# Two-layer graph network: neighbour aggregation, then masked four-head attention

A Trainium2 kernel in raw Bass, and a series of changes to it. Each change is traced through the code, then its result is given.

Layer 0 turns the adjacency matrix into a byte mask kept in SBUF and leaves its node features and projections in DRAM scratch. Layer 1 walks 16 groups, one per head and strip of 1024 rows, each in 16 steps of k taken as eight pairs. ScalarE and VectorE write sign bytes into the ring sgn, VectorE masks them and derives the ring pos, and TensorE multiplies both rings with val into eight PSUM banks. ScalarE (read_minus) and VectorE (read_plus) scale and join the two sums in total, after which the group is normalised, passed through the exponential, added to x1 and stored by SP. Counting semaphores order every ring slot, bank and buffer across the engines.

## The inputs

The reference program's inputs, by name, type and shape:

~~~text
x: float32 [4096, 256]
adj: int32 [4096, 4096]
L0_gnn_W_self: float32 [256, 256]
L0_gnn_b_self: float32 [256]
L0_gnn_W_nb: float32 [256, 256]
L0_gnn_b_nb: float32 [256]
L0_gnn_W_comb: float32 [512, 256]
L0_gnn_b_comb: float32 [256]
L1_gnn_W: float32 [256, 256]
L1_gnn_a_l: float32 [4, 64]
L1_gnn_a_r: float32 [4, 64]
~~~

## The kernel

This version passes the check below. Parts that the changes do not touch are left out, as marked.

~~~python
from contextlib import ExitStack
import concourse.bass as bass
from concourse import mybir
F32 = mybir.dt.float32
F16 = mybir.dt.float16
BF16 = mybir.dt.bfloat16
F8 = mybir.dt.float8e4
I32 = mybir.dt.int32
I8 = mybir.dt.int8
U8 = mybir.dt.uint8
U16 = mybir.dt.uint16
ALU = mybir.AluOpType
ACT = mybir.ActivationFunctionType
AX_X = mybir.AxisListType.X
P = 128
N = 4096
D = 256
H = 4
DK = D // H
NK = N // (2 * P)
NT = 2 * NK
ONE = 0xB8
SIGN_BITS = 0x80808080 - (1 << 32)
TWO_BITS = 0x40404040
WSCALE = 256.0
GSCALE = 16.0
VSCALE = 256.0
EPS = 1e-5
SLOPE = 0.2
DV = DK + 1
STRIP = 1024
NS = N // STRIP
NJ = STRIP // P
NG = H * NS
VBLK = 2 * DV
CH = 4
NCH = NK // CH
NQ = NK // 2
ZR = 8
PR = 8
def build(nc, x, adj, W_self, b_self, W_nb, b_nb, W_comb, b_comb, W, a_l, a_r, out):
    own_d = nc.dram_tensor("own_scratch", (NK, P, 2 * D), F32, kind="Internal").ap()
    x1_d = nc.dram_tensor("x1_scratch", (NT, P, D), F32, kind="Internal").ap()
    wh_d = nc.dram_tensor("wh_scratch", (NT, P, D), F32, kind="Internal").ap()
    s_d = nc.dram_tensor("s_scratch", (NG, STRIP), F32, kind="Internal").ap()
    s0_d = nc.dram_tensor("s0_scratch", (1, STRIP), F32, kind="Internal").ap()
    with ExitStack() as ctx:
        mask = ctx.enter_context(nc.sbuf_tensor("mask", [P, NK, N], U16))
        sr = ctx.enter_context(nc.sbuf_tensor("sr", [P, NT, 2 * H], F32))
        diag = ctx.enter_context(nc.sbuf_tensor("diag", [P, 2 * P], U16))
        ident = ctx.enter_context(nc.sbuf_tensor("ident", [P, P], F32))
        mask32 = mask[:, :, :].bitcast(I32)
        layer0(nc, x, adj, W_self, b_self, W_nb, b_nb, W_comb, b_comb, W, a_l, a_r,
               own_d, x1_d, wh_d, s0_d, mask, mask32, sr, diag, ident)
        layer1(nc, x1_d, wh_d, s_d, s0_d, mask32, sr, ident, out)
def layer0(nc, x, adj, W_self, b_self, W_nb, b_nb, W_comb, b_comb, W, a_l, a_r,
# ... lines 57 to 59 left out
    HALF = N // 2
    HK = NK // 2
    NP2 = NK // 2
    E1 = D + 2 * H
    with ExitStack() as ctx:
        def sb(name, shape, dt):
            return ctx.enter_context(nc.sbuf_tensor(name, shape, dt))
        def psum(name, shape, dt):
            return ctx.enter_context(nc.psum_tensor(name, shape, dt))
        def sem(name):
            return ctx.enter_context(nc.semaphore(name))
        def early(k, at, n):
            return mask[:, k, N // 2 + 2 * at:N // 2 + 2 * (at + n)].bitcast(F32)
# ... lines 73 to 122 left out
        ps_hT = [ps_h, ps_w]
        waits_passed = sem("waits_passed")
        weights_in = sem("weights_in")
        zeroed = sem("zeroed")
# ... lines 127 to 175 left out
        def _(sp):
            sp.dma_start(xin[:, 0, :], x_v[0]).then_inc(x_in[0], 16)
            for i, w in enumerate((W_self, W_nb)):
                sp.dma_start(w_in[i], w.rearrange("(c p) d -> p c d", p=P)).then_inc(weights_in, 16)
            sp.dma_start(wc, W_comb.rearrange("(c p) d -> p c d", p=P)).then_inc(weights_in, 16)
            sp.dma_start(xin[:, 1, :], x_v[1]).then_inc(x_in[1], 16)
            with nc.allow_non_contiguous_dma(reason="bias vectors as columns, 256 elements each"):
                for i, b in enumerate((b_self, b_nb)):
                    sp.dma_start(bcol[:, 2 * i:2 * i + 2], b.rearrange("(c p) -> p c", p=P)
                                 ).then_inc(weights_in, 16)
            sp.dma_start(w_raw[:, :, 0:D], W.rearrange("(c p) d -> p c d", p=P)).then_inc(weights_in, 16)
            sp.dma_start(bcomb, b_comb.rearrange("(a d) -> a d", a=1).partition_broadcast(P)
                         .rearrange("p a d -> p (a d)")).then_inc(weights_in, 16)
            for i, a in enumerate((a_l, a_r)):
                sp.dma_start(abc[:, i, :], a.rearrange("(o h) d -> o (h d)", o=1).partition_broadcast(P)
                             .rearrange("p a d -> p (a d)")).then_inc(weights_in, 16)
            def rows(k, e):
                for f in range(2):
                    if not (isinstance(k, int) and k == 0 and e == 0):
                        sp.wait_ge(bits_ready, (k * 2 + e) * 2 - 1 + f)
                    sp.dma_start(stage[:, f, :],
                                 adj_v[bass.ds(k, 1), :, e * N + f * HALF:e * N + (f + 1) * HALF]
                                 .rearrange("o p m -> p (o m)")).then_inc(stage_in[f], 16)
            rows(0, 0)
            with sp.Fori(0, NP2 - 1) as i:
                for b in range(2):
                    sp.wait_ge(h_ready, i * 2 + b + 1)
                    sp.dma_start(xin[:, b, :], x_v[bass.ds(i * 2 + (b + 2), 1)].rearrange("o p d -> p (o d)")
                                 ).then_inc(x_in[b], 16)
            rows(0, 1)
            with sp.Fori(1, NK) as k:
                for e in range(2):
                    rows(k, e)
            sp.wait_ge(sr_ready, NJ)
            with nc.allow_non_contiguous_dma("s is turned from a column into a row"):
                sp.dma_start(s0_d.rearrange("o (j p) -> p (o j)", p=P),
                             sr[:, 0:NJ, 0:1].rearrange("p j o -> p (j o)")).then_inc(late_out, 16)
            sp.wait_ge(wh_ready, NT)
            sp.dma_start(wh_d[NT - 1], wh[:, 1, :]).then_inc(late_out, 16)
            sp.wait_ge(late_out, 32)
        @block.gpsimd
        def _(pool):
# ... lines 218 to 237 left out
            def keep(k, e):
                for f in range(2):
                    pool.wait_ge(words_copied, (k * 2 + e) * 2 + (f + 1))
                    hold(pool, waits_passed)
                    nc.gpsimd.tensor_copy(
                        mask32[:, f * HK:(f + 1) * HK, bass.ds((k * 2 + e) * (P // 2), P // 2)],
                        mT[:, e, f * HK * P:(f + 1) * HK * P].bitcast(I32).rearrange("p (k n) -> p k n", k=HK)
                    ).then_inc(kept, 1)
            def row(k, e):
                for dst, src in ((xt, x_v), (own, own_d)):
                    pool.dma_start(dst[:, e, :], src[bass.ds(k, 1), :, e * D:(e + 1) * D]
                                   .rearrange("o p d -> p (o d)")).then_inc(row_in[e], 16)
            def store_x1(k, e):
                pool.wait_ge(x1m_ready, k * 2 + (e + 1))
                pool.dma_start(x1_d[bass.ds(k * 2 + e, 1)].rearrange("o p d -> p (o d)"), x1[:, e, :]
                               ).then_inc(x1_out[e], 16)
            def store_wh(t, e):
                pool.wait_ge(wh_ready, t + 1)
                pool.dma_start(wh_d[bass.ds(t, 1)].rearrange("o p d -> p (o d)"), wh[:, e, :]
                               ).then_inc(wh_out[e], 16)
# ... lines 258 to 285 left out
        def _(pe):
            pe.wait_ge(weights_in, 16 * 9)
            pe.wait_ge(consts, 4)
            for i in range(2):
                for c in range(2):
                    for q in range(2):
                        last = nc.tensor.transpose(ps_t32[i][:, (q * 2 + c) * P:(q * 2 + c + 1) * P],
                                                   w_in[i][:, c, q * P:(q + 1) * P], ident[:, :])
                last.then_inc(wT_ready, 1)
            for c in range(2):
                for i in range(2):
                    if c == 0:
                        pe.wait_ge(wT_copied, i + 1)
                    for q in range(2):
                        last = nc.tensor.matmul(ps_mm[c][:, i * D:(i + 1) * D],
                                                wT[i][:, q, c * P:(c + 1) * P], wc[:, 2 * i + q, :],
                                                start=(i == 0 and q == 0), stop=(q == 1),
                                                skip_group_check=True)
                last.then_inc(wmm_ready, 1)
            pe.wait_ge(bwide_ready, 1)
            for q in range(4):
                last = nc.tensor.matmul(ps_t32[0][:, 0:D], bwide[:, q, :], wc[:, q, :],
                                        start=(q == 0), stop=(q == 3))
            last.then_inc(wmm_ready, 1)
            def transposes(k, b):
                pe.wait_ge(h_ready, k + 1)
                pe.wait_ge(hT_copied, k + 1)
                for q in range(4):
                    last = nc.tensor.transpose(ps_hT[b][:, q * P:(q + 1) * P],
                                               h[:, b, q * P:(q + 1) * P], ident[:, :])
                last.then_inc(hT_ready, 1)
            def products(k, b, e):
                if e == 0:
                    pe.wait_ge(hT_copied, k + 3)
                    pe.wait_ge(mm_free, 2 * k + 2)
                for c in range(2):
                    for hp, wp in ((0, 0), (0, 1), (1, 0)):
                        last = nc.tensor.matmul(ps_mm[2 * b + e][:, :],
                                                hT[hp][:, b, (2 * e + c) * P:(2 * e + c + 1) * P],
                                                ab[wp][:, c, :], start=(c == 0 and hp + wp == 0),
                                                stop=(c == 1 and hp == 1))
                last.then_inc(mm_ready, 1)
            transposes(0, 0)
            transposes(1, 1)
# ... lines 330 to 339 left out
            def words(t, e):
                for f in range(2):
                    pe.wait_ge(bits_ready, t * 2 + (f + 1))
                    if not isinstance(t, int) or t >= 1:
                        pe.wait_ge(words_copied, t * 2 + (f - 1))
                    w = bits[:, f, :].bitcast(BF16)
                    for q in range(HK):
                        last = nc.tensor.transpose(ps_t[f][:, q * P:(q + 1) * P], w[:, q * P:(q + 1) * P],
                                                   identb[:, :])
                    last.then_inc(words_ready, 1)
            def sums(t, e, f):
                if f == 0:
                    pe.wait_ge(words_copied, t * 2 + 2)
                    if not isinstance(t, int) or t >= 2:
                        pe.wait_ge(x1_ready, t - 1)
                    hold(pe, waits_passed)
                m = mT[:, e, :].bitcast(F8).rearrange("p (k n b) -> p k b n", k=NK, b=2)
                for kk in range(f * HK, (f + 1) * HK):
# ... lines 358 to 360 left out
                if f == 1:
                    last.then_inc(agg_ready, 1)
            def turn_h1(t, e):
                pe.wait_ge(h1_ready, t + 1)
                if not isinstance(t, int) or t >= 1:
                    pe.wait_ge(h1T_copied, t)
                for c in range(2):
                    last = nc.tensor.transpose(ps_h[:, c * P:(c + 1) * P], h1[:, e, c * P:(c + 1) * P], ident[:, :])
                last.then_inc(h1T_ready, 1)
            def wh_product(t, e):
                pe.wait_ge(h1T_copied, t + 1)
                if not isinstance(t, int) or t >= 1:
                    pe.wait_ge(sr_ready, t)
                for c in range(2):
                    for hp, wp in ((0, 0), (0, 1), (1, 0)):
                        last = nc.tensor.matmul(ps_w[:, 0:E1], h1T[:, e, hp, c * P:(c + 1) * P],
                                                wext[:, wp, c, :], start=(c == 0 and hp + wp == 0),
                                                stop=(c == 1 and hp == 1))
                last.then_inc(wh_mm_ready, 1)
            def tile(t, e, first=False, final=False):
                sums(t, e, 0)
                if not final:
                    words(t + 1, 1 - e)
                if not first:
                    turn_h1(t - 1, 1 - e)
                sums(t, e, 1)
                if not first:
                    wh_product(t - 1, 1 - e)
# ... lines 389 to 401 left out
        def _(act):
            act.wait_ge(consts, 4)
            def stds(k):
                act.wait_ge(var_ready, k + 1)
                nc.scalar.activation(std, mv[:, :, 1], ACT.Sqrt, bias=eps[:, 0:1]).then_inc(std_ready, 1)
            def norm(k, b):
                act.wait_ge(norm_ready, k + 1)
                if not isinstance(k, int) or k >= 2:
                    act.wait_ge(hT_ready, k - 1)
                for e in range(2):
                    last = nc.scalar.activation(h[:, b, e * D:(e + 1) * D], xin[:, b, e * D:(e + 1) * D], ACT.Relu,
                                                bias=shift[:, e:e + 1], scale=rstd[:, e:e + 1])
                last.then_inc(h_ready, 1)
            def high_hT(k, b):
                act.wait_ge(hT_ready, k + 1)
                nc.scalar.activation(hT[0][:, b, :], ps_hT[b][:, :], ACT.Copy).then_inc(hT_high, 1)
            def highs(k, b):
                for e in range(2):
                    act.wait_ge(mm_ready, k * 2 + (e + 1))
                    nc.scalar.activation(g[:, bass.ds(k * 2 + e, 1), 0:D], ps_mm[2 * b + e][:, D:2 * D].unsqueeze(1),
                                         ACT.Copy, scale=GSCALE / WSCALE).then_inc(high_ready, 1)
# ... lines 423 to 445 left out
            def degrees(t):
                for f in range(2):
                    if not isinstance(t, int) or t or f:
                        act.wait_ge(deg_ready, t * 2 + f)
                    act.wait_ge(bits_ready, t * 2 + (f + 1))
                    nc.scalar.activation(junk[:, :], bits[:, f, :], ACT.Copy,
                                         accum_out=degp[:, bass.ds(t, 1), f:f + 1].rearrange("p o f -> p (o f)")
                                         ).then_inc(deg_ready, 1)
            def norm1(t, e):
                act.wait_ge(var1_ready, t + 1)
                nc.scalar.activation(std1[:, :], mv1[:, 1:2], ACT.Sqrt, bias=eps[:, 0:1]).then_inc(std1_ready, 1)
                act.wait_ge(norm1_ready, t + 1)
                if not isinstance(t, int) or t >= 2:
                    act.wait_ge(h1T_ready, t - 1)
                nc.scalar.activation(h1[:, e, :], x1[:, e, :], ACT.Relu, bias=shift1[:, 0:1], scale=rstd1[:, 0:1]
                                     ).then_inc(h1_ready, 1)
                nc.scalar.activation(x1[:, e, :], x1[:, e, :], ACT.Copy, bias=-1.0).then_inc(x1m_ready, 1)
            def high_h1T(t, e):
                act.wait_ge(h1T_ready, t + 1)
                nc.scalar.activation(h1T[:, e, 0, :], ps_h[:, 0:D], ACT.Copy).then_inc(h1T_high, 1)
            def copy_wh(t, e, k):
                act.wait_ge(wh_mm_ready, t + 1)
                if not isinstance(k, int) or k:
                    act.wait_ge(wh_out[e], k * 16)
                nc.scalar.activation(wh[:, e, :], ps_w[:, 0:D], ACT.Copy, scale=VSCALE / WSCALE).then_inc(wh_ready, 1)
                nc.scalar.activation(sr[:, bass.ds(t, 1), :], ps_w[:, D:E1].unsqueeze(1), ACT.Copy,
                                     scale=1.0 / WSCALE).then_inc(sr_ready, 1)
# ... lines 473 to 480 left out
            def two_tiles(k):
                high_h1T(k * 2 - 1, 1)
                degrees(k * 2 + 2)
                copy_wh(k * 2 - 1, 1, k - 1)
                norm1(k * 2, 0)
                high_h1T(k * 2, 0)
                degrees(k * 2 + 3)
                copy_wh(k * 2, 0, k)
                norm1(k * 2 + 1, 1)
# ... lines 490 to 501 left out
        def _(dve):
            dve.sem_inc(hT_copied, 2)
            dve.sem_inc(mm_free, 4)
            def variances(k, b, i):
                dve.wait_ge(x_in[b], (i + 1) * 16)
                for e in range(2):
                    last = nc.vector.bn_stats(stats[:, e, :], xin[:, b, e * D:(e + 1) * D])
                last.then_inc(dve_step, 1)
                dve.wait_ge(dve_step, k * 2 + 1)
                if not isinstance(k, int) or k:
                    dve.wait_ge(h_ready, k)
                hold(dve, waits_passed)
                for e in range(2):
                    last = nc.vector.bn_aggr(mv[:, e, :], stats[:, e, :])
                last.then_inc(var_ready, 1)
            def factors(k):
                dve.wait_ge(std_ready, k + 1)
                nc.vector.reciprocal(rstd, std).then_inc(dve_step, 1)
                dve.wait_ge(dve_step, k * 2 + 2)
                nc.vector.scalar_tensor_tensor(shift, mv[:, :, 0], -1.0, rstd, ALU.mult, ALU.mult
                                               ).then_inc(norm_ready, 1)
            def low_hT(k, b):
                dve.wait_ge(hT_high, k + 1)
                nc.vector.tensor_tensor(hT[1][:, b, :], ps_hT[b][:, :], hT[0][:, b, :], ALU.subtract
                                        ).then_inc(hT_copied, 1)
            def outputs(k, b, i):
                if not isinstance(i, int) or i:
                    dve.wait_ge(own_out[b], i * 16)
                for e in range(2):
                    bank = ps_mm[2 * b + e]
                    dve.wait_ge(high_ready, k * 2 + (e + 1))
                    nc.vector.scalar_tensor_tensor(ownA[:, b, e * D:(e + 1) * D], bank[:, 0:D], 1.0 / WSCALE,
                                                   cbias, ALU.mult, ALU.add).then_inc(own_ready, 1)
                    nc.vector.scalar_tensor_tensor(g[:, bass.ds(k * 2 + e, 1), D:2 * D].rearrange("p o d -> p (o d)"),
                                                   bank[:, D:2 * D], GSCALE / WSCALE,
# ... lines 537 to 559 left out
            dve.wait_ge(wmm_ready, 3)
            nc.vector.tensor_tensor(cbias, ps_t32[0][:, 0:D], bcomb, ALU.add).then_inc(ab_ready, 1)
            low_hT(0, 0)
            dve.wait_ge(ab_high, 3)
# ... lines 564 to 566 left out
            def two_pairs(i):
                for b in range(2):
                    variances(i * 2 + (b + 2), b, i + 1)
                    low_hT(i * 2 + (b + 1), 1 - b)
                    factors(i * 2 + (b + 2))
                    outputs(i * 2 + b, b, i)
# ... lines 573 to 575 left out
            def to_bits(t):
                for f in range(2):
                    dve.wait_ge(stage_in[f], (t + 1) * 16)
                    if not (isinstance(t, int) and t == 0):
                        dve.wait_ge(words_ready, t * 2 + (f - 1))
                        dve.wait_ge(deg_ready, t * 2 + (f - 1))
                    nc.vector.tensor_scalar(bits[:, f, :], stage[:, f, :], 0.0, float(ONE), ALU.is_gt, ALU.mult
                                            ).then_inc(bits_ready, 1)
            def copy_words(t, e):
                for f in range(2):
                    dve.wait_ge(words_ready, t * 2 + (f + 1))
                    if not isinstance(t, int) or t >= 2:
                        if f == 0:
                            dve.wait_ge(agg_ready, t - 1)
                        dve.wait_ge(kept, t * 2 + (f - 3))
                    nc.vector.tensor_copy(mT[:, e, f * HK * P:(f + 1) * HK * P], ps_t[f][:, :]
                                          ).then_inc(words_copied, 1)
            def post(t, e, k):
                STEPS = 7
                def link(ins, n):
                    ins.then_inc(post_step, 1)
                    dve.wait_ge(post_step, t * STEPS + n)
# ... lines 598 to 614 left out
                if not isinstance(t, int) or t >= 1:
                    dve.wait_ge(h1_ready, t)
                hold(dve, waits_passed)
                nc.vector.bn_aggr(mv1[:, :], stats1[:, :]).then_inc(var1_ready, 1)
                dve.wait_ge(std1_ready, t + 1)
# ... lines 620 to 622 left out
            def low_h1T(t, e):
                dve.wait_ge(h1T_high, t + 1)
                nc.vector.tensor_tensor(h1T[:, e, 1, :], ps_h[:, 0:D], h1T[:, e, 0, :], ALU.subtract
                                        ).then_inc(h1T_copied, 1)
            def set_self_edges(k):
                dve.wait_ge(kept, k * 4 + 4)
                hold(dve, waits_passed)
                blk = mask32[:, bass.ds(k, 1), bass.ds(k * P, P)].rearrange("p o n -> p (o n)")
                nc.vector.tensor_tensor(blk, blk, diag[:, :].bitcast(I32), ALU.bitwise_or).then_inc(self_edges, 1)
            low_hT(NK - 1, 1)
            to_bits(0)
# ... lines 634 to 660 left out
def layer1(nc, x1_d, wh_d, s_d, s0_d, mask32, sr, ident, out):
    x1_v = x1_d.rearrange("(s j) p (h d) -> s h p j d", j=NJ, h=H)
    wh_v = wh_d.rearrange("t p (h d) -> h p t d", h=H)
    out_v = out.rearrange("(s k p e) (h d) -> s h e p k d", s=NS, p=P, e=2, h=H)
    WS = STRIP // 2
    with ExitStack() as ctx:
        def sb(name, shape, dt):
            return ctx.enter_context(nc.sbuf_tensor(name, shape, dt))
        def sem(name):
            return ctx.enter_context(nc.semaphore(name))
        fac = sb("fac", [P, 4, H, NT], F32)
        rbias = sb("rbias", [P, 2, H, NT], F32)
        srow = sb("srow", [P, 2, STRIP], F32)
        sgn = sb("sgn", [P, ZR, 2 * STRIP], I8)
        pos = sb("pos", [P, PR, WS], I32)
        val = sb("val", [P, NT, 2 * VBLK], F16)
        whx = sb("whx", [P, NT, DV], F32)
        vtmp = sb("vtmp", [P, 2, 2 * CH, DV], F32)
        total = sb("total", [P, NJ, VBLK], F32)
        den = sb("den", [P, 2, NJ], F32)
        y = total[:, :, 0:DK]
        ey = total[:, :, DV:DV + DK]
        x1s = sb("x1s", [P, NJ, DK], F32)
        acc = [ctx.enter_context(nc.psum_tensor(f"acc{j}", [P, 512], F32)) for j in range(NJ)]
        spare = total[:, :, :].rearrange("p j n -> p (j n)")
        def by_head(at):
            return spare[:, at:at + H * NT].rearrange("p (h t) -> p h t", h=H)
        s_c, dr, y_c, bound = (by_head(i * H * NT) for i in range(4))
        ex = spare[:, 4 * H * NT:6 * H * NT].rearrange("p (i h t) -> p i h t", i=2, h=H)
        s_row = spare[:, 6 * H * NT:7 * H * NT]
        rmax = spare[:, 7 * H * NT:7 * H * NT + H]
        rall = spare[:, 7 * H * NT + H:7 * H * NT + 2 * H]
        ps_s = acc[NJ - 1][:, 0:P]
        rmax_ready = sem("rmax_ready")
        rall_ready = sem("rall_ready")
        s_compact = sem("s_compact")
        sT_ready = sem("sT_ready")
        s_row_ready = sem("s_row_ready")
        s_out = sem("s_out")
        rbias_ready = sem("rbias_ready")
        expo_step = sem("expo_step")
        expo_ready = sem("expo_ready")
        fac_ready = sem("fac_ready")
        fac_halved = sem("fac_halved")
        waits_passed = sem("waits_passed3")
        ones_set = sem("ones_set")
        s_in = [sem(f"s_in{i}") for i in range(2)]
        wh_first = [sem(f"wh_first{i}") for i in range(2)]
        wh_in = sem("wh_in")
        x1_in = sem("x1_in")
        act_signs = sem("act_signs")
        dve_signs = sem("dve_signs")
        z_ready = sem("z_ready")
        pos_ready = sem("pos_ready")
        pe_pair = sem("pe_pair")
        pe_bank = sem("pe_bank")
        tmp_ready = sem("tmp_ready")
        hi_ready = sem("hi_ready")
        val_ready = sem("val_ready")
        minus_ready = sem("minus_ready")
        plus_ready = sem("plus_ready")
        num_ready = sem("num_ready")
        den_step = sem("den_step")
        div_ready = sem("div_ready")
        exp_ready = sem("exp_ready")
        add_step = sem("add_step")
        y_ready = sem("y_ready")
        stored = sem("stored")
        block = ctx.enter_context(nc.Block())
        def wait_pair(eng, gr, q):
            if q < 0:
                gr, q = gr - 1, q + NQ
            if gr < 0:
                return
            if q < NQ - 1:
                eng.wait_ge(pe_pair, gr * (NQ - 1) + q + 1)
            else:
                eng.wait_ge(pe_bank, (gr + 1) * NJ)
        @block.sync
        def _(sp):
            def load_s(gr):
                sp.dma_start(srow[:, gr % 2, :], s_d[gr:gr + 1, :].partition_broadcast(P)
                             .rearrange("p o n -> p (o n)")).then_inc(s_in[gr % 2], 16)
            def load_x1(gr):
                if gr:
                    sp.wait_ge(y_ready, gr)
                sp.dma_start(x1s[:, :, :], x1_v[gr % NS, gr // NS]).then_inc(x1_in, 16)
            def load_wh(h):
                sp.wait_ge(tmp_ready, h * NCH * 2)
                sp.dma_start(whx[:, :, 0:DK], wh_v[h]).then_inc(wh_in, 16)
            def store(gr):
                sp.wait_ge(y_ready, gr + 1)
                for e in range(2):
                    sp.dma_start(out_v[gr % NS, gr // NS, e],
                                 total[:, e:NJ:2, 0:DK]).then_inc(stored, 16)
            def next_s(gr):
                sp.wait_ge(act_signs, gr * ASIGN)
                sp.wait_ge(dve_signs, gr * DSIGN)
                load_s(gr + 1)
            sp.dma_start(srow[:, 0, :], s0_d[0:1, :].partition_broadcast(P).rearrange("p o n -> p (o n)")
                         ).then_inc(s_in[0], 16)
            sp.wait_ge(s_row_ready, 1)
            sp.dma_start(s_d.rearrange("g (j p) -> (g j) p", p=P), s_row).then_inc(s_out, 16)
            sp.wait_ge(s_out, 16)
            load_s(1)
            load_x1(0)
            for gr in range(1, NG):
                if gr % NS == 2 and gr // NS < H - 1:
                    load_wh(gr // NS + 1)
                if gr < NG - 1:
                    next_s(gr)
                store(gr - 1)
                load_x1(gr)
            store(NG - 1)
            sp.wait_ge(stored, 32 * NG)
        @block.gpsimd
        def _(pool):
            nc.gpsimd.memset(whx[:, :, DK:DV], VSCALE).then_inc(ones_set, 1)
            pool.wait_ge(rmax_ready, 1)
            nc.gpsimd.partition_all_reduce(rall, rmax, P, bass.bass_isa.ReduceOp.max
                                           ).then_inc(rall_ready, 1)
        @block.tensor
        def _(pe):
            pe.wait_ge(s_compact, 1)
            nc.tensor.transpose(ps_s, s_c.rearrange("p h t -> p (h t)"), ident[:, :]).then_inc(sT_ready, 1)
            pe.wait_ge(s_row_ready, 1)
            def bytes_of(t):
                return t.bitcast(F8).rearrange("p (n b) -> p b n", b=2)
            with pe.Fori(0, NG) as gr:
                for k in range(NK):
                    if k % CH == 0:
                        pe.wait_ge(val_ready, gr // NS * (NCH * 2) + (k // CH + 1) * 2)
                    if k % 2 == 0:
                        pe.wait_ge(pos_ready, gr * NQ + (k // 2 + 1))
                        hold(pe, waits_passed)
                    for j in range(NJ):
                        if k == 0:
                            pe.wait_ge(plus_ready, gr * NJ + (j + 1))
                            hold(pe, waits_passed)
                        for b in range(2):
                            first = k == 0 and b == 0
                            final = k == NK - 1 and b == 1
                            for br, m in enumerate((pos[:, k % PR, :], sgn[:, k % ZR, :].bitcast(I32))):
                                last = nc.tensor.matmul(
                                    acc[j][:, br * VBLK:(br + 1) * VBLK],
                                    bytes_of(m[:, j * (P // 2):(j + 1) * (P // 2)])[:, b, :],
                                    val[:, 2 * k + b, br * VBLK:(br + 1) * VBLK],
                                    start=first and br == 0, stop=final, skip_group_check=True)
                        if k == NK - 1:
                            last.then_inc(pe_bank, 1)
                    if k % 2 == 1 and k < NK - 1:
                        last.then_inc(pe_pair, 1)
        @block.scalar
        def _(act):
            act.wait_ge(sT_ready, 1)
            nc.scalar.activation(s_row, ps_s, ACT.Copy).then_inc(s_row_ready, 1)
            for i, (t0, t1) in enumerate(((0, 2 * CH), (2 * CH, NT))):
                act.dma_start(whx[:, t0:t1, 0:DK], wh_v[0, :, t0:t1, :]).then_inc(wh_first[i], 16)
            act.wait_ge(rbias_ready, 1)
            def signs(gr, q):
                if q == 0:
                    act.wait_ge(s_in[gr % 2], (gr // 2 + 1) * 16)
                wait_pair(act, gr, q - ZR // 2)
                for k in (2 * q, 2 * q + 1):
                    for b in range(2):
                        if not dve_has(k, b):
                            nc.scalar.activation(sign_bytes(sgn, k, b), srow[:, gr % 2, :], ACT.Sign,
                                                 bias=rbias[:, 0, gr // NS, 2 * k + b:2 * k + b + 1]
                                                 ).then_inc(act_signs, 1)
            def highs(h, c):
                if h:
                    wait_pair(act, h * NS - 1, CH // 2 * (c + 1) - 1)
                for br in range(2):
                    act.wait_ge(tmp_ready, (h * NCH + c) * 2 + br + 1)
                    nc.scalar.activation(val[:, 2 * CH * c:2 * CH * (c + 1), br * VBLK:br * VBLK + DV], vtmp[:, br],
                                         ACT.Copy).then_inc(hi_ready, 1)
            def read_minus(gr):
                for j in range(NJ):
                    act.wait_ge(pe_bank, gr * NJ + (j + 1))
                    if j == 0 and gr:
                        act.wait_ge(stored, gr * 32)
                    nc.scalar.activation(total[:, j, :], acc[j][:, VBLK:2 * VBLK], ACT.Copy,
                                         scale=fac_col(fac, 3, gr, j)).then_inc(minus_ready, 1)
            def exps(gr):
                act.wait_ge(div_ready, gr + 1)
                nc.scalar.activation(ey, y, ACT.Exp).then_inc(exp_ready, 1)
            for gr in range(NG):
                for q in range(NQ):
                    if gr == 0 and q == 2:
                        act.wait_ge(expo_ready, 1)
                        nc.scalar.activation(fac[:, 0, :, :], dr, ACT.Exp)
                        nc.scalar.activation(fac[:, 1, :, :], dr, ACT.Exp, scale=SLOPE)
                        nc.scalar.activation(fac[:, 2:4, :, :], ex, ACT.Exp).then_inc(fac_ready, 1)
                        highs(0, 0)
                    signs(gr, q)
                    if gr and q == 1:
                        if gr == 1:
                            act.wait_ge(fac_ready, 1)
                        read_minus(gr - 1)
                    if gr and q == 5:
                        exps(gr - 1)
                    for h, c in rest_at(gr, q):
                        highs(h, c)
            read_minus(NG - 1)
            exps(NG - 1)
        @block.vector
        def _(dve):
            nc.vector.tensor_reduce(rmax, sr[:, :, H:2 * H].rearrange("p t h -> p h t"), AX_X, ALU.max
                                    ).then_inc(rmax_ready, 1)
            nc.vector.tensor_copy(s_c, sr[:, :, 0:H].rearrange("p t h -> p h t")).then_inc(s_compact, 1)
# ... lines 871 to 873 left out
            def exponents():
# ... lines 875 to 877 left out
                r_all = rall.unsqueeze(2).to_broadcast([P, H, NT])
                nc.vector.tensor_tensor(y_c, s_c, r_all, ALU.add).then_inc(expo_step, 1)
                nc.vector.tensor_tensor(dr, rbias[:, 0], r_all, ALU.subtract)
                dve.wait_ge(expo_step, 2)
                nc.vector.scalar_tensor_tensor(bound, y_c, SLOPE, y_c, ALU.mult, ALU.max).then_inc(expo_step, 1)
                dve.wait_ge(expo_step, 3)
                nc.vector.tensor_tensor(ex[:, 0], y_c, bound, ALU.subtract)
                nc.vector.scalar_tensor_tensor(ex[:, 1], y_c, SLOPE, bound, ALU.mult, ALU.subtract
                                               ).then_inc(expo_ready, 1)
            def signs(gr, q):
                if q == NQ:
                    gr, q = gr + 1, 0
                if gr == NG:
                    return
                if q == 0:
                    dve.wait_ge(s_in[gr % 2], (gr // 2 + 1) * 16)
                wait_pair(dve, gr, q - ZR // 2)
                for k in (2 * q, 2 * q + 1):
                    if dve_has(k, 1):
                        nc.vector.tensor_scalar(sign_bytes(sgn, k, 1).bitcast(U8), srow[:, gr % 2, :],
                                                rbias[:, 1, gr // NS, 2 * k + 1:2 * k + 2], 255.0, ALU.is_lt, ALU.mult
                                                ).then_inc(dve_signs, 1)
            def z_of(gr, q):
                dve.wait_ge(dve_signs, gr * DSIGN + sum(dve_has(i, b) for i in range(2 * q + 2) for b in range(2)))
                dve.wait_ge(act_signs, gr * ASIGN + sum(not dve_has(i, b) for i in range(2 * q + 2) for b in range(2)))
                slot = 2 * q % ZR
                sg = sgn[:, slot:slot + 2, :].bitcast(I32)
                nc.vector.scalar_tensor_tensor(sg, sg, SIGN_BITS,
                                               mask32[:, 2 * q:2 * q + 2, gr % NS * WS:(gr % NS + 1) * WS],
                                               ALU.bitwise_xor, ALU.bitwise_and).then_inc(z_ready, 1)
            def pos_of(gr, q):
                dve.wait_ge(z_ready, gr * NQ + q + 1)
                wait_pair(dve, gr, q - PR // 2)
                nc.vector.tensor_scalar(pos[:, 2 * q % PR:2 * q % PR + 2, :],
                                        sgn[:, 2 * q % ZR:2 * q % ZR + 2, :].bitcast(I32), 1, TWO_BITS,
                                        ALU.logical_shift_right, ALU.bitwise_and).then_inc(pos_ready, 1)
            def products(h, c):
                if h:
                    dve.wait_ge(wh_in, h * 16)
                    dve.wait_ge(val_ready, (h * NCH + c) * 2)
                else:
                    dve.wait_ge(wh_first[0 if c == 0 else 1], 16)
                    if c:
                        dve.wait_ge(val_ready, c * 2)
                    else:
                        dve.wait_ge(ones_set, 1)
# ... lines 924 to 929 left out
            def lows(h, c):
                for br in range(2):
                    at = br * VBLK
                    dve.wait_ge(hi_ready, (h * NCH + c) * 2 + br + 1)
                    nc.vector.tensor_tensor(val[:, 2 * CH * c:2 * CH * (c + 1), at + DV:at + VBLK], vtmp[:, br],
                                            val[:, 2 * CH * c:2 * CH * (c + 1), at:at + DV], ALU.subtract
                                            ).then_inc(val_ready, 1)
            def read_plus(gr):
                for j in range(NJ):
                    dve.wait_ge(minus_ready, gr * NJ + (j + 1))
                    nc.vector.scalar_tensor_tensor(total[:, j, :], acc[j][:, 0:VBLK], fac_col(fac, 2, gr, j),
                                                   total[:, j, :], ALU.mult, ALU.add).then_inc(plus_ready, 1)
            def sums(gr):
                dve.wait_ge(plus_ready, (gr + 2) * NJ)
                nc.vector.tensor_tensor(total[:, :, 0:DV], total[:, :, 0:DV], total[:, :, DV:VBLK], ALU.add
                                        ).then_inc(num_ready, 1)
            def denominators(gr):
                dve.wait_ge(num_ready, gr + 1)
                nc.vector.tensor_scalar(den[:, 0, :], total[:, :, DK], 1e-30, None, ALU.max).then_inc(den_step, 1)
                dve.wait_ge(den_step, gr * 2 + 1)
                nc.vector.reciprocal(den[:, 1, :], den[:, 0, :]).then_inc(den_step, 1)
            def divide(gr):
                dve.wait_ge(den_step, gr * 2 + 2)
                nc.vector.tensor_tensor(y, total[:, :, 0:DK],
                                        den[:, 1, :].unsqueeze(2).to_broadcast([P, NJ, DK]), ALU.mult
                                        ).then_inc(div_ready, 1)
            def add_x1(gr):
                dve.wait_ge(exp_ready, gr + 1)
                dve.wait_ge(x1_in, (gr + 1) * 16)
                nc.vector.scalar_tensor_tensor(ey, ey, 1.0, x1s[:, :, :], ALU.min, ALU.add
                                               ).then_inc(add_step, 1)
            def finish(gr):
                dve.wait_ge(add_step, gr + 1)
                nc.vector.scalar_tensor_tensor(y, y, 0.0, ey, ALU.max, ALU.add
                                               ).then_inc(y_ready, 1)
            dve.wait_ge(rbias_ready, 1)
            dve.sem_inc(plus_ready, NJ)
            signs(0, 0)
            for gr in range(NG):
                for q in range(NQ):
                    z_of(gr, q)
                    signs(gr, q + 1)
                    if gr == 0 and q == 0:
                        exponents()
                    if gr == 0 and q == 1:
                        products(0, 0)
                        lows(0, 0)
                        nc.vector.tensor_scalar(fac[:, 2], fac[:, 2], 0.5, None, ALU.mult).then_inc(fac_halved, 1)
                    if gr and q == 1:
                        if gr == 1:
                            dve.wait_ge(fac_halved, 1)
                        read_plus(gr - 1)
                    if gr and q == 2:
                        sums(gr - 1)
                    if gr and q == 3:
                        denominators(gr - 1)
                        divide(gr - 1)
                    if gr and q == 6:
                        add_x1(gr - 1)
                    if gr and q == 7:
                        finish(gr - 1)
                    for h, c in rest_at(gr, q):
# ... lines 992 to 994 left out
                    pos_of(gr, q)
            read_plus(NG - 1)
            sums(NG - 1)
            denominators(NG - 1)
            divide(NG - 1)
            add_x1(NG - 1)
            finish(NG - 1)
def products_at(gr, q):
    if q < 0:
        gr, q = gr - 1, q + NQ
    if gr == 0:
        return {1: ((0, 1),), 2: ((0, 2),), 3: ((0, 3),)}.get(q, ())
    if gr % NS == NS - 1 and 0 < gr < NG - 1:
        return {3: ((gr // NS + 1, 0),), 5: ((gr // NS + 1, 1),), 7: ((gr // NS + 1, 2),)}.get(q, ())
    if gr % NS == 0 and gr > 0:
        return {1: ((gr // NS, 3),)}.get(q, ())
    return ()
def rest_at(gr, q):
    return products_at(gr, q - 1) if gr == 0 else products_at(gr, q - 2)
def hold(eng, waits_passed):
    eng.sem_inc(waits_passed, 1)
def dve_has(k, b):
    return b == 1 and k % 2 == 1
ASIGN = sum(not dve_has(k, b) for k in range(NK) for b in range(2))
DSIGN = NT - ASIGN
def sign_bytes(sgn, k, b):
    return sgn[:, k % ZR, :].rearrange("p (n b) -> p b n", b=2)[:, b, :]
def fac_col(fac, i, gr, j):
    return fac[:, i, :, :].rearrange("p h t -> p (h t)")[:, gr * NJ + j:gr * NJ + j + 1]
_INS = ["x", "adj", "L0_gnn_W_self", "L0_gnn_b_self", "L0_gnn_W_nb", "L0_gnn_b_nb", "L0_gnn_W_comb",
        "L0_gnn_b_comb", "L1_gnn_W", "L1_gnn_a_l", "L1_gnn_a_r"]
def kernel(**inputs):
# ... lines 1027 to 1032 left out
    for name in _INS:
        a = _np.ascontiguousarray(inputs[name])
        arrays[f"in_{name}"] = a
        args.append(nc.dram_tensor(f"in_{name}", a.shape, _mybir.dt.from_np(a.dtype), kind="ExternalInput").ap())
    out = nc.dram_tensor("out", (N, D), F32, kind="ExternalOutput").ap()
# ... lines 1038 to 1041 left out
~~~

## The check

Each version is built for the chip and then run in the instruction-level simulator with its race detector on. The run must end, and the outputs must be finite and agree with the reference within bounds. A version can fail by a data race (a PSUM bank conflict among them), a semaphore race, a deadlock, NaN or inf, wrong values, a read of memory that it has not written, or a refusal by the build. The simulator fills memory that was never written with NaN and refuses most reads of bytes that still belong to an earlier tile.

## Change 1, to the kernel above

~~~diff
--- before.py
+++ after.py
@@ -37,7 +37,7 @@
 NCH = NK // CH
 NQ = NK // 2
 ZR = 8
-PR = 8
+PR = 4
 def build(nc, x, adj, W_self, b_self, W_nb, b_nb, W_comb, b_comb, W, a_l, a_r, out):
     own_d = nc.dram_tensor("own_scratch", (NK, P, 2 * D), F32, kind="Internal").ap()
     x1_d = nc.dram_tensor("x1_scratch", (NT, P, D), F32, kind="Internal").ap()
@@ -678,8 +678,8 @@
         vtmp = sb("vtmp", [P, 2, 2 * CH, DV], F32)
         total = sb("total", [P, NJ, VBLK], F32)
         den = sb("den", [P, 2, NJ], F32)
-        y = total[:, :, 0:DK]
-        ey = total[:, :, DV:DV + DK]
+        y = sb("yout", [P, NJ, DK], F32)
+        ey = sb("ey", [P, NJ, DK], F32)
         x1s = sb("x1s", [P, NJ, DK], F32)
         acc = [ctx.enter_context(nc.psum_tensor(f"acc{j}", [P, 512], F32)) for j in range(NJ)]
         spare = total[:, :, :].rearrange("p j n -> p (j n)")
@@ -704,7 +704,7 @@
         fac_halved = sem("fac_halved")
         waits_passed = sem("waits_passed3")
         ones_set = sem("ones_set")
-        s_in = [sem(f"s_in{i}") for i in range(2)]
+        s_in = sem("s_in")
         wh_first = [sem(f"wh_first{i}") for i in range(2)]
         wh_in = sem("wh_in")
         x1_in = sem("x1_in")
@@ -740,7 +740,7 @@
         def _(sp):
             def load_s(gr):
                 sp.dma_start(srow[:, gr % 2, :], s_d[gr:gr + 1, :].partition_broadcast(P)
-                             .rearrange("p o n -> p (o n)")).then_inc(s_in[gr % 2], 16)
+                             .rearrange("p o n -> p (o n)")).then_inc(s_in, 16)
             def load_x1(gr):
                 if gr:
                     sp.wait_ge(y_ready, gr)
@@ -752,16 +752,18 @@
                 sp.wait_ge(y_ready, gr + 1)
                 for e in range(2):
                     sp.dma_start(out_v[gr % NS, gr // NS, e],
-                                 total[:, e:NJ:2, 0:DK]).then_inc(stored, 16)
+                                 y[:, :, :].rearrange("p (k e) d -> p e k d", e=2)[:, e]).then_inc(stored, 16)
             def next_s(gr):
                 sp.wait_ge(act_signs, gr * ASIGN)
                 sp.wait_ge(dve_signs, gr * DSIGN)
+                sp.wait_ge(s_in, gr * 16)
                 load_s(gr + 1)
             sp.dma_start(srow[:, 0, :], s0_d[0:1, :].partition_broadcast(P).rearrange("p o n -> p (o n)")
-                         ).then_inc(s_in[0], 16)
+                         ).then_inc(s_in, 16)
             sp.wait_ge(s_row_ready, 1)
             sp.dma_start(s_d.rearrange("g (j p) -> (g j) p", p=P), s_row).then_inc(s_out, 16)
             sp.wait_ge(s_out, 16)
+            sp.wait_ge(s_in, 16)
             load_s(1)
             load_x1(0)
             for gr in range(1, NG):
@@ -819,7 +821,7 @@
             act.wait_ge(rbias_ready, 1)
             def signs(gr, q):
                 if q == 0:
-                    act.wait_ge(s_in[gr % 2], (gr // 2 + 1) * 16)
+                    act.wait_ge(s_in, (gr + 1) * 16)
                 wait_pair(act, gr, q - ZR // 2)
                 for k in (2 * q, 2 * q + 1):
                     for b in range(2):
@@ -838,12 +840,12 @@
                 for j in range(NJ):
                     act.wait_ge(pe_bank, gr * NJ + (j + 1))
                     if j == 0 and gr:
-                        act.wait_ge(stored, gr * 32)
+                        act.wait_ge(div_ready, gr)
                     nc.scalar.activation(total[:, j, :], acc[j][:, VBLK:2 * VBLK], ACT.Copy,
                                          scale=fac_col(fac, 3, gr, j)).then_inc(minus_ready, 1)
             def exps(gr):
                 act.wait_ge(div_ready, gr + 1)
-                nc.scalar.activation(ey, y, ACT.Exp).then_inc(exp_ready, 1)
+                nc.scalar.activation(ey[:, :, :], y[:, :, :], ACT.Exp).then_inc(exp_ready, 1)
             for gr in range(NG):
                 for q in range(NQ):
                     if gr == 0 and q == 2:
@@ -890,7 +892,7 @@
                 if gr == NG:
                     return
                 if q == 0:
-                    dve.wait_ge(s_in[gr % 2], (gr // 2 + 1) * 16)
+                    dve.wait_ge(s_in, (gr + 1) * 16)
                 wait_pair(dve, gr, q - ZR // 2)
                 for k in (2 * q, 2 * q + 1):
                     if dve_has(k, 1):
@@ -950,17 +952,19 @@
                 nc.vector.reciprocal(den[:, 1, :], den[:, 0, :]).then_inc(den_step, 1)
             def divide(gr):
                 dve.wait_ge(den_step, gr * 2 + 2)
-                nc.vector.tensor_tensor(y, total[:, :, 0:DK],
+                if gr:
+                    dve.wait_ge(stored, gr * 32)
+                nc.vector.tensor_tensor(y[:, :, :], total[:, :, 0:DK],
                                         den[:, 1, :].unsqueeze(2).to_broadcast([P, NJ, DK]), ALU.mult
                                         ).then_inc(div_ready, 1)
             def add_x1(gr):
                 dve.wait_ge(exp_ready, gr + 1)
                 dve.wait_ge(x1_in, (gr + 1) * 16)
-                nc.vector.scalar_tensor_tensor(ey, ey, 1.0, x1s[:, :, :], ALU.min, ALU.add
+                nc.vector.scalar_tensor_tensor(ey[:, :, :], ey[:, :, :], 1.0, x1s[:, :, :], ALU.min, ALU.add
                                                ).then_inc(add_step, 1)
             def finish(gr):
                 dve.wait_ge(add_step, gr + 1)
-                nc.vector.scalar_tensor_tensor(y, y, 0.0, ey, ALU.max, ALU.add
+                nc.vector.scalar_tensor_tensor(y[:, :, :], y[:, :, :], 0.0, ey[:, :, :], ALU.max, ALU.add
                                                ).then_inc(y_ready, 1)
             dve.wait_ge(rbias_ready, 1)
             dve.sem_inc(plus_ready, NJ)
@@ -1004,7 +1008,7 @@
         gr, q = gr - 1, q + NQ
     if gr == 0:
         return {1: ((0, 1),), 2: ((0, 2),), 3: ((0, 3),)}.get(q, ())
-    if gr % NS == NS - 1 and 0 < gr < NG - 1:
+    if gr % NS == NS - 1 and gr < NG - 1:
         return {3: ((gr // NS + 1, 0),), 5: ((gr // NS + 1, 1),), 7: ((gr // NS + 1, 2),)}.get(q, ())
     if gr % NS == 0 and gr > 0:
         return {1: ((gr // NS, 3),)}.get(q, ())
~~~

The change gives y and ey their own SBUF tensors, halves the pos ring, merges the s_in semaphores into one, makes read_minus wait on div_ready and divide on stored, and trims a products_at condition. Two things are to be checked: whether each (gr + 1) * 16 wait on s_in proves that srow load complete, and whether div_ready covers every earlier access to total that read_minus overwrites.

The s0_d load brings `s_in` to 16, and `sp.wait_ge(s_in, 16)` holds load_s(1) until then, so group 0's wait proves its load. Group 1 waits for 32, but next_s(1) asks only for 16 before load_s(2), so two loads could share one count. That fault needs next_s(1) past `sp.wait_ge(act_signs, gr * ASIGN)`, 24 signs. On total, plus_ready, num_ready and den_step chain the vector steps up to divide, and exps, finish and store use the new tensors, so div_ready covers it.

What decides is products_at. rest_at(0, 0) calls products_at(0, -1), which becomes gr -1, q 7. As -1 % 4 is 3 and -1 < 15, it returns ((0, 2),). After signs(0, 0), with act_signs at 3, ScalarE enters highs(0, 2) and waits for tmp_ready at 5. VectorE draws the same pair at q 0, and lows(0, 2) waits for hi_ready at 5, which only highs adds. `products(0, 0)` stands behind it at q == 1. Both queues are strict FIFO, so both stop, and load_s(2) is never issued.

Verdict: it deadlocks.

Result: the version deadlocked.

~~~text
DeadlockException: Deadlock detected!
simulate(): machine quiescent with 20 timeline(s) still parked — deadlock:
  core 0 I-1882: parked on SemWait { wait: SyncWait { sync_type: semaphore, id: 174, ant_name: Some("act_signs"), wait_mode: sem_ge_imm, wait_value: Some(24), wait_reg: None }, receive_overhead_ns: 0 }
  core 0 I-2628: parked on SemWait { wait: SyncWait { sync_type: semaphore, id: 180, ant_name: Some("tmp_ready"), wait_mode: sem_ge_imm, wait_value: Some(5), wait_reg: None }, receive_overhead_ns: 8 }
  core 0 I-2630: parked on DeviceAcquire { device: Engine { engine: Activation, component: WAIT_STAGE }, role: OTHER, parts: DeviceParts { mask: 65535, mode: 0 } }
  core 0 I-2631: parked on DeviceAcquire { device: Engine { engine: Activation, component: WAIT_STAGE }, role: OTHER, parts: DeviceParts { mask: 65535, mode: 0 } }
[cut]
~~~

## Change 2, to the kernel above

~~~diff
--- before.py
+++ after.py
@@ -843,7 +843,7 @@
                                          scale=fac_col(fac, 3, gr, j)).then_inc(minus_ready, 1)
             def exps(gr):
                 act.wait_ge(div_ready, gr + 1)
-                nc.scalar.activation(ey, y, ACT.Exp).then_inc(exp_ready, 1)
+                nc.scalar.activation(ey[:, :, :], y[:, :, :], ACT.Exp).then_inc(exp_ready, 1)
             for gr in range(NG):
                 for q in range(NQ):
                     if gr == 0 and q == 2:
@@ -950,7 +950,9 @@
                 nc.vector.reciprocal(den[:, 1, :], den[:, 0, :]).then_inc(den_step, 1)
             def divide(gr):
                 dve.wait_ge(den_step, gr * 2 + 2)
-                nc.vector.tensor_tensor(y, total[:, :, 0:DK],
+                if gr:
+                    dve.wait_ge(stored, gr * 32)
+                nc.vector.tensor_tensor(y[:, :, :], total[:, :, 0:DK],
                                         den[:, 1, :].unsqueeze(2).to_broadcast([P, NJ, DK]), ALU.mult
                                         ).then_inc(div_ready, 1)
             def add_x1(gr):
@@ -960,7 +962,7 @@
                                                ).then_inc(add_step, 1)
             def finish(gr):
                 dve.wait_ge(add_step, gr + 1)
-                nc.vector.scalar_tensor_tensor(y, y, 0.0, ey, ALU.max, ALU.add
+                nc.vector.scalar_tensor_tensor(y[:, :, :], y[:, :, :], 0.0, ey[:, :, :], ALU.max, ALU.add
                                                ).then_inc(y_ready, 1)
             dve.wait_ge(rbias_ready, 1)
             dve.sem_inc(plus_ready, NJ)
~~~

The change adds a wait on stored to divide for every group after the first, and writes y and ey as full slices in exps, divide and finish. Two things are to be checked: whether stored can reach gr * 32 without needing anything that follows divide(gr) on the vector engine, and whether the full slices of y and ey address the same elements of total as the bare names.

store(gr - 1) is two DMAs of 16 each, so the first gr stores bring stored to gr * 32. On ScalarE, read_minus(gr) already has `act.wait_ge(stored, gr * 32)` in front of its first copy. Its minus_ready counts gate read_plus(gr), plus_ready at (gr + 2) * NJ gates sums(gr), num_ready gates denominators(gr), and den_step at gr * 2 + 2 gates divide(gr). Whenever divide(gr) has passed its den_step wait, stored therefore stands at gr * 32 already. The new wait asks for nothing that follows it and cannot close a circle.

y is the access pattern `total[:, :, 0:DK]`, 128 by 8 by 64. A full slice of each dimension keeps its start, steps and counts, so `y[:, :, :]` names words 0 to 63 of each 130-word row. In the same way `ey[:, :, :]` names words 65 to 128, as the bare `ey` in add_x1 does. The two ranges are disjoint, and div_ready, exp_ready and add_step still order exps, add_x1 and finish over the same words.

Verdict: it passes the check.

Result: the version passed the check.

## Change 3, to the kernel above

~~~diff
--- before.py
+++ after.py
@@ -838,7 +838,7 @@
                 for j in range(NJ):
                     act.wait_ge(pe_bank, gr * NJ + (j + 1))
                     if j == 0 and gr:
-                        act.wait_ge(stored, gr * 32)
+                        act.wait_ge(div_ready, gr)
                     nc.scalar.activation(total[:, j, :], acc[j][:, VBLK:2 * VBLK], ACT.Copy,
                                          scale=fac_col(fac, 3, gr, j)).then_inc(minus_ready, 1)
             def exps(gr):
~~~

The change makes read_minus wait for div_ready at gr, instead of stored at gr * 32, before it writes total for a later group. Two things are to be checked: whether the DMAs of store(gr - 1) have finished reading total before read_minus(gr) overwrites it, and whether add_x1(gr - 1) and finish(gr - 1) have finished with y and ey in total by then.

store(0) is two SP DMAs that read `total[:, e:NJ:2, 0:DK]` once y_ready is 1, each adding 16 to stored. read_minus(1) rewrites all 130 words of each `total[:, j, :]`, and its first copy now waits only for pe_bank at 9 and div_ready at 1. divide(0) supplies div_ready at q == 3 of vector group 1, while finish(0), which releases the store, comes at q == 7. The bank count follows group 1's matmuls, and none of their inputs waits for stored. Nothing on ScalarE's path thus tells when the DMAs have read total. The copy for j 0 can overwrite words 0 to 63 while store(0) still reads them, so group 0's output can take group 1's partial sums: a data race.

add_x1(0) and finish(0) stand ahead of pos_of(1, 7) in the vector queue. The k 14 matmuls wait for pos_ready at 16 from that op, and pe_bank 9 follows them. VectorE is strict FIFO (the Trainium skill, "PSUM — Partial Sum Buffer"), so that count is posted behind both. The store has no such order.

Verdict: it fails with a data race.

Result: the version failed with a data race.

~~~text
RaceCondition: Single-core race (core 0)
WRITE(total) without proper synchronization with prior op READ(total) that updates stored to 16, but this WRITE only waited on stored >= 0. The prior op is SDMA packets on HWDGE queue of SP (qSPDynamicHW) engines 0,1,2,3,4,5,6,7,8,9,10,11,12,13,14,15 (#96 on engine 0).
Prior Instruction I-1883 :  SP DMACopy wait:S[y_ready]>=1 out=[dt.float32@out_set:[[512, 128], [65536, 4], [1, 64]]] in=[dt.float32@total_set:[[1040, 128], [260, 4], [1, 64]]] queue=qSPDynamicHW mode=Copy oob_is_err=True cce_op=AluOpType.bypass single_packet=False ant_dge_precooked=True  update:S[stored]+=16
[cut]
~~~

## Change 4, on top of change 2

~~~diff
--- before.py
+++ after.py
@@ -37,7 +37,7 @@
 NCH = NK // CH
 NQ = NK // 2
 ZR = 8
-PR = 8
+PR = 4
 def build(nc, x, adj, W_self, b_self, W_nb, b_nb, W_comb, b_comb, W, a_l, a_r, out):
     own_d = nc.dram_tensor("own_scratch", (NK, P, 2 * D), F32, kind="Internal").ap()
     x1_d = nc.dram_tensor("x1_scratch", (NT, P, D), F32, kind="Internal").ap()
@@ -678,8 +678,8 @@
         vtmp = sb("vtmp", [P, 2, 2 * CH, DV], F32)
         total = sb("total", [P, NJ, VBLK], F32)
         den = sb("den", [P, 2, NJ], F32)
-        y = total[:, :, 0:DK]
-        ey = total[:, :, DV:DV + DK]
+        y = sb("yout", [P, NJ, DK], F32)
+        ey = sb("ey", [P, NJ, DK], F32)
         x1s = sb("x1s", [P, NJ, DK], F32)
         acc = [ctx.enter_context(nc.psum_tensor(f"acc{j}", [P, 512], F32)) for j in range(NJ)]
         spare = total[:, :, :].rearrange("p j n -> p (j n)")
@@ -704,7 +704,7 @@
         fac_halved = sem("fac_halved")
         waits_passed = sem("waits_passed3")
         ones_set = sem("ones_set")
-        s_in = [sem(f"s_in{i}") for i in range(2)]
+        s_in = sem("s_in")
         wh_first = [sem(f"wh_first{i}") for i in range(2)]
         wh_in = sem("wh_in")
         x1_in = sem("x1_in")
@@ -740,7 +740,7 @@
         def _(sp):
             def load_s(gr):
                 sp.dma_start(srow[:, gr % 2, :], s_d[gr:gr + 1, :].partition_broadcast(P)
-                             .rearrange("p o n -> p (o n)")).then_inc(s_in[gr % 2], 16)
+                             .rearrange("p o n -> p (o n)")).then_inc(s_in, 16)
             def load_x1(gr):
                 if gr:
                     sp.wait_ge(y_ready, gr)
@@ -752,16 +752,18 @@
                 sp.wait_ge(y_ready, gr + 1)
                 for e in range(2):
                     sp.dma_start(out_v[gr % NS, gr // NS, e],
-                                 total[:, e:NJ:2, 0:DK]).then_inc(stored, 16)
+                                 y[:, :, :].rearrange("p (k e) d -> p e k d", e=2)[:, e]).then_inc(stored, 16)
             def next_s(gr):
                 sp.wait_ge(act_signs, gr * ASIGN)
                 sp.wait_ge(dve_signs, gr * DSIGN)
+                sp.wait_ge(s_in, gr * 16)
                 load_s(gr + 1)
             sp.dma_start(srow[:, 0, :], s0_d[0:1, :].partition_broadcast(P).rearrange("p o n -> p (o n)")
-                         ).then_inc(s_in[0], 16)
+                         ).then_inc(s_in, 16)
             sp.wait_ge(s_row_ready, 1)
             sp.dma_start(s_d.rearrange("g (j p) -> (g j) p", p=P), s_row).then_inc(s_out, 16)
             sp.wait_ge(s_out, 16)
+            sp.wait_ge(s_in, 16)
             load_s(1)
             load_x1(0)
             for gr in range(1, NG):
@@ -819,7 +821,7 @@
             act.wait_ge(rbias_ready, 1)
             def signs(gr, q):
                 if q == 0:
-                    act.wait_ge(s_in[gr % 2], (gr // 2 + 1) * 16)
+                    act.wait_ge(s_in, (gr + 1) * 16)
                 wait_pair(act, gr, q - ZR // 2)
                 for k in (2 * q, 2 * q + 1):
                     for b in range(2):
@@ -838,7 +840,7 @@
                 for j in range(NJ):
                     act.wait_ge(pe_bank, gr * NJ + (j + 1))
                     if j == 0 and gr:
-                        act.wait_ge(stored, gr * 32)
+                        act.wait_ge(div_ready, gr)
                     nc.scalar.activation(total[:, j, :], acc[j][:, VBLK:2 * VBLK], ACT.Copy,
                                          scale=fac_col(fac, 3, gr, j)).then_inc(minus_ready, 1)
             def exps(gr):
@@ -890,7 +892,7 @@
                 if gr == NG:
                     return
                 if q == 0:
-                    dve.wait_ge(s_in[gr % 2], (gr // 2 + 1) * 16)
+                    dve.wait_ge(s_in, (gr + 1) * 16)
                 wait_pair(dve, gr, q - ZR // 2)
                 for k in (2 * q, 2 * q + 1):
                     if dve_has(k, 1):
@@ -958,7 +960,7 @@
             def add_x1(gr):
                 dve.wait_ge(exp_ready, gr + 1)
                 dve.wait_ge(x1_in, (gr + 1) * 16)
-                nc.vector.scalar_tensor_tensor(ey, ey, 1.0, x1s[:, :, :], ALU.min, ALU.add
+                nc.vector.scalar_tensor_tensor(ey[:, :, :], ey[:, :, :], 1.0, x1s[:, :, :], ALU.min, ALU.add
                                                ).then_inc(add_step, 1)
             def finish(gr):
                 dve.wait_ge(add_step, gr + 1)
~~~

The change gives y and ey their own SBUF tensors, halves the pos ring, replaces the two s_in semaphores by one with added waits on the sync engine, and makes read_minus wait on div_ready. Two things are to be checked: whether div_ready covers every earlier access to total before read_minus overwrites it, and whether each load counted on s_in is complete before load_s issues the next.

read_minus(gr) rewrites total once div_ready is gr, which divide(gr - 1) posts. Before it, plus_ready gates sums, num_ready gates denominators and den_step gates divide, so every vector access of group gr - 1 to total is finished. exps, add_x1 and finish use yout and ey, and store reads y, which divide guards by `dve.wait_ge(stored, gr * 32)`. The first place holds.

The s0_d load brings s_in to 16, and load_s(1) is to bring it to 32. next_s(1) then waits for act_signs at 24, dve_signs at 8 and `sp.wait_ge(s_in, gr * 16)`, which is 16 and was met before load_s(1). So load_s(2) can go out with load_s(1) in flight. The 24 signs belong to group 0, and ScalarE's wait for s_in at 32 in signs(1, 0) follows them, so load_s(2) is not ordered after that wait either. A DMA's 16 arrives in parts (the Trainium skill, "DMA: Bandwidth & Descriptors"): ten from load_s(1) and six from load_s(2) take the count from 16 to 32, and `srow[:, 1, :]` can be read half landed. That is a semaphore race.

Verdict: it fails with a semaphore race.

Result: the version failed with a semaphore race.

~~~text
SemaphoreRace: SP (I-1883) increments semaphore 169:s_in from 32 to 48 and is not ordered after Activation (I-2673)'s wait for it >= 32, which can be met by SP (I-1878) (incremented it to 32) and also by this update: on hardware the wait may pass after either.
~~~

## Change 5, on top of change 2

~~~diff
--- before.py
+++ after.py
@@ -37,7 +37,7 @@
 NCH = NK // CH
 NQ = NK // 2
 ZR = 8
-PR = 8
+PR = 4
 def build(nc, x, adj, W_self, b_self, W_nb, b_nb, W_comb, b_comb, W, a_l, a_r, out):
     own_d = nc.dram_tensor("own_scratch", (NK, P, 2 * D), F32, kind="Internal").ap()
     x1_d = nc.dram_tensor("x1_scratch", (NT, P, D), F32, kind="Internal").ap()
@@ -678,8 +678,8 @@
         vtmp = sb("vtmp", [P, 2, 2 * CH, DV], F32)
         total = sb("total", [P, NJ, VBLK], F32)
         den = sb("den", [P, 2, NJ], F32)
-        y = total[:, :, 0:DK]
-        ey = total[:, :, DV:DV + DK]
+        y = sb("yout", [P, NJ, DK], F32)
+        ey = sb("ey", [P, NJ, DK], F32)
         x1s = sb("x1s", [P, NJ, DK], F32)
         acc = [ctx.enter_context(nc.psum_tensor(f"acc{j}", [P, 512], F32)) for j in range(NJ)]
         spare = total[:, :, :].rearrange("p j n -> p (j n)")
@@ -752,7 +752,7 @@
                 sp.wait_ge(y_ready, gr + 1)
                 for e in range(2):
                     sp.dma_start(out_v[gr % NS, gr // NS, e],
-                                 total[:, e:NJ:2, 0:DK]).then_inc(stored, 16)
+                                 y[:, :, :].rearrange("p (k e) d -> p e k d", e=2)[:, e]).then_inc(stored, 16)
             def next_s(gr):
                 sp.wait_ge(act_signs, gr * ASIGN)
                 sp.wait_ge(dve_signs, gr * DSIGN)
@@ -838,7 +838,7 @@
                 for j in range(NJ):
                     act.wait_ge(pe_bank, gr * NJ + (j + 1))
                     if j == 0 and gr:
-                        act.wait_ge(stored, gr * 32)
+                        act.wait_ge(div_ready, gr)
                     nc.scalar.activation(total[:, j, :], acc[j][:, VBLK:2 * VBLK], ACT.Copy,
                                          scale=fac_col(fac, 3, gr, j)).then_inc(minus_ready, 1)
             def exps(gr):
@@ -958,7 +958,7 @@
             def add_x1(gr):
                 dve.wait_ge(exp_ready, gr + 1)
                 dve.wait_ge(x1_in, (gr + 1) * 16)
-                nc.vector.scalar_tensor_tensor(ey, ey, 1.0, x1s[:, :, :], ALU.min, ALU.add
+                nc.vector.scalar_tensor_tensor(ey[:, :, :], ey[:, :, :], 1.0, x1s[:, :, :], ALU.min, ALU.add
                                                ).then_inc(add_step, 1)
             def finish(gr):
                 dve.wait_ge(add_step, gr + 1)
~~~

The change gives y and ey their own SBUF tensors, stores from y, halves the pos ring to four slots, and makes read_minus wait on div_ready instead of stored. Two things are to be checked: whether div_ready covers every earlier access to total before read_minus overwrites it, and whether pos_of waits for the matmuls that read a pos slot before refilling it, without a cycle of waits.

read_minus(gr) overwrites total when div_ready is gr, posted by divide(gr - 1). That op stands behind plus_ready, num_ready and den_step, so read_plus, sums and denominators of group gr - 1 are complete. exps, add_x1, finish and store now work on yout and ey, and `dve.wait_ge(stored, gr * 32)` keeps divide off y until the stores have read it. No access to total is left uncovered. The pos ring shrinks from 16 KiB to 8 KiB per partition, which holds the two new 2 KiB tensors.

pos_of(gr, q) writes slots 2q % 4 and the next, last filled for pair q - 2, and `wait_pair(dve, gr, q - PR // 2)` waits for exactly that pair. Its count sits on the pair's last matmul or on the bank counts, and matmuls complete in order. Pair q - 2 needs pos_of(gr, q - 2), issued earlier. Pair 0 also needs read_plus(gr - 1), issued at q == 1, before pos_of(gr, 2). In group 0 its val chunk comes from lows(0, 0), also at q == 1; rest_at brings chunks 1, 2 and 3 at q 2, 3 and 4, before pos_of waits for pairs 2, 4 and 6. There is no circle.

Verdict: it passes the check.

Result: the version passed the check.

## Change 6, to the kernel above

~~~diff
--- before.py
+++ after.py
@@ -713,6 +713,7 @@
         z_ready = sem("z_ready")
         pos_ready = sem("pos_ready")
         pe_pair = sem("pe_pair")
+        pe_neg = sem("pe_neg")
         pe_bank = sem("pe_bank")
         tmp_ready = sem("tmp_ready")
         hi_ready = sem("hi_ready")
@@ -732,10 +733,14 @@
                 gr, q = gr - 1, q + NQ
             if gr < 0:
                 return
-            if q < NQ - 1:
-                eng.wait_ge(pe_pair, gr * (NQ - 1) + q + 1)
+            if q < NQ - 2:
+                eng.wait_ge(pe_pair, gr * (NCH - 1) + q // 2 + 1)
             else:
                 eng.wait_ge(pe_bank, (gr + 1) * NJ)
+        def wait_neg(eng, gr, q):
+            if gr * NQ + q >= 0:
+                eng.wait_ge(pe_neg, (gr * NQ + q) // 2 + 1)
+                eng.wait_ge(pos_ready, gr * NQ + q + 1)
         @block.sync
         def _(sp):
             def load_s(gr):
@@ -786,29 +791,35 @@
             pe.wait_ge(s_row_ready, 1)
             def bytes_of(t):
                 return t.bitcast(F8).rearrange("p (n b) -> p b n", b=2)
+            def branch(c, j, br, ring, size):
+                for k in range(CH * c, CH * (c + 1)):
+                    for b in range(2):
+                        last = nc.tensor.matmul(
+                            acc[j][:, br * VBLK:(br + 1) * VBLK],
+                            bytes_of(ring[:, k % size, j * (P // 2):(j + 1) * (P // 2)])[:, b, :],
+                            val[:, 2 * k + b, br * VBLK:(br + 1) * VBLK],
+                            start=br == 1 and k == 0 and b == 0, stop=k == NK - 1 and b == 1,
+                            skip_group_check=True)
+                return last
+            z32 = sgn[:, :, :].bitcast(I32)
             with pe.Fori(0, NG) as gr:
-                for k in range(NK):
-                    if k % CH == 0:
-                        pe.wait_ge(val_ready, gr // NS * (NCH * 2) + (k // CH + 1) * 2)
-                    if k % 2 == 0:
-                        pe.wait_ge(pos_ready, gr * NQ + (k // 2 + 1))
-                        hold(pe, waits_passed)
+                for c in range(NCH):
+                    pe.wait_ge(val_ready, gr // NS * (NCH * 2) + (c + 1) * 2)
+                    pe.wait_ge(z_ready, gr * NQ + (2 * c + 2))
+                    hold(pe, waits_passed)
                     for j in range(NJ):
-                        if k == 0:
+                        if c == 0:
                             pe.wait_ge(plus_ready, gr * NJ + (j + 1))
                             hold(pe, waits_passed)
-                        for b in range(2):
-                            first = k == 0 and b == 0
-                            final = k == NK - 1 and b == 1
-                            for br, m in enumerate((pos[:, k % PR, :], sgn[:, k % ZR, :].bitcast(I32))):
-                                last = nc.tensor.matmul(
-                                    acc[j][:, br * VBLK:(br + 1) * VBLK],
-                                    bytes_of(m[:, j * (P // 2):(j + 1) * (P // 2)])[:, b, :],
-                                    val[:, 2 * k + b, br * VBLK:(br + 1) * VBLK],
-                                    start=first and br == 0, stop=final, skip_group_check=True)
-                        if k == NK - 1:
+                        last = branch(c, j, 1, z32, ZR)
+                    last.then_inc(pe_neg, 1)
+                    pe.wait_ge(pos_ready, gr * NQ + (2 * c + 2))
+                    hold(pe, waits_passed)
+                    for j in range(NJ):
+                        last = branch(c, j, 0, pos, PR)
+                        if c == NCH - 1:
                             last.then_inc(pe_bank, 1)
-                    if k % 2 == 1 and k < NK - 1:
+                    if c < NCH - 1:
                         last.then_inc(pe_pair, 1)
         @block.scalar
         def _(act):
@@ -820,7 +831,7 @@
             def signs(gr, q):
                 if q == 0:
                     act.wait_ge(s_in[gr % 2], (gr // 2 + 1) * 16)
-                wait_pair(act, gr, q - ZR // 2)
+                wait_neg(act, gr, q - ZR // 2)
                 for k in (2 * q, 2 * q + 1):
                     for b in range(2):
                         if not dve_has(k, b):
@@ -891,7 +902,7 @@
                     return
                 if q == 0:
                     dve.wait_ge(s_in[gr % 2], (gr // 2 + 1) * 16)
-                wait_pair(dve, gr, q - ZR // 2)
+                wait_neg(dve, gr, q - ZR // 2)
                 for k in (2 * q, 2 * q + 1):
                     if dve_has(k, 1):
                         nc.vector.tensor_scalar(sign_bytes(sgn, k, 1).bitcast(U8), srow[:, gr % 2, :],
~~~

The change runs the matmuls chunk by chunk, all sgn products before the pos products, and frees sgn slots through a new pe_neg semaphore with wait_neg. Two things are to be checked: whether wait_neg and the regrouped wait_pair thresholds cover all readers of a reused slot without a cycle of waits, and whether one start on the br == 1 columns begins both sums in each acc bank correctly.

signs(gr, q) refills the sgn slots of pair q - 4, which z_of, pos_of and the br 1 matmuls read. pe_neg counts four chunks a group, so `(gr * NQ + q) // 2 + 1` covers that pair's matmuls, and pos_ready at gr * NQ + q + 1 covers its pos_of, itself behind z_ready. Only br 0 matmuls read pos; wait_pair takes three pe_pair counts a group, then pe_bank, each posted after a chunk's br 0 work. VectorE's signs(gr, q + 1) needs pair q - 3's chunk, hence z_of up to q - 2, issued earlier. Chunk 0 is first asked for at q 3, after read_plus(gr - 1), or in group 0 lows(0, 0), at q 1. No wait points forward.

Each acc bank is 2 KiB, with br 0 in columns 0 to 129 and br 1 in 130 to 259. Its first matmul of a group is br 1 at k 0, b 0, with start, behind plus_ready for that bank. Start clears the written bits of the whole bank in the quadrants written, here all four (the Trainium skill, "PSUM — Partial Sum Buffer"). The first br 0 matmul finds clear bits and overwrites; later ones add.

Verdict: it passes the check.

Result: the version passed the check.

## Change 7, on top of change 6

~~~diff
--- before.py
+++ after.py
@@ -831,7 +831,7 @@
             def signs(gr, q):
                 if q == 0:
                     act.wait_ge(s_in[gr % 2], (gr // 2 + 1) * 16)
-                wait_neg(act, gr, q - ZR // 2)
+                wait_pair(act, gr, q - ZR // 2)
                 for k in (2 * q, 2 * q + 1):
                     for b in range(2):
                         if not dve_has(k, b):
@@ -902,7 +902,7 @@
                     return
                 if q == 0:
                     dve.wait_ge(s_in[gr % 2], (gr // 2 + 1) * 16)
-                wait_neg(dve, gr, q - ZR // 2)
+                wait_pair(dve, gr, q - ZR // 2)
                 for k in (2 * q, 2 * q + 1):
                     if dve_has(k, 1):
                         nc.vector.tensor_scalar(sign_bytes(sgn, k, 1).bitcast(U8), srow[:, gr % 2, :],
~~~

The change makes both signs functions wait through wait_pair instead of wait_neg before refilling sgn slots, leaving the pe_neg increments in place. Two things are to be checked: whether wait_pair's chunk thresholds imply that both the matmuls and pos_of have finished reading the sgn slots, and whether the pos products that signs now waits for can complete without anything issued after that wait.

signs(gr, q) reuses the sgn slots of pair q - 4, and wait_pair waits for that pair's chunk: pe_pair at gr * 3 + q // 2 + 1 for the first three chunks, pe_bank for the last. Those counts sit on br 0 matmuls. In program order TensorE runs the chunk's br 1 matmuls first, and matmuls complete in order, so the sgn reads are done. Before br 0 it also waits for `pos_ready, gr * NQ + (2 * c + 2)`, so pos_of for both pairs of the chunk has read sgn, and z_of stands before pos_of through z_ready. All readers are covered.

On VectorE, signs(gr, q + 1) runs in step q and needs the chunk of pair q - 3. That chunk ends at pair q - 2 or sooner, so its pos_of ops were issued in earlier steps. In group 0 the first such wait is signs(0, 4) in step 3, on chunk 0: pos_of(0, 1) and lows(0, 0) belong to step 1. ScalarE's signs(gr, q) needs pos_of up to q - 3, whose signs it issued earlier. Bank reuse needs read_plus(gr - 1), at step 1. The waits point backwards only.

Verdict: it passes the check.

Result: the version passed the check.
